# Attention pass: source indices copied on chip by ScalarE, and a reworked signal and instruction order for segment maxima, differences and the gap exponent

A Trainium2 kernel in raw Bass, reviewed for correctness before it was run.

## The reference

~~~python
import numpy as np
import jax
import jax.numpy as jnp
def _softmax(x, axis=-1):
    return jax.nn.softmax(x, axis=axis)
def _gelu(x):
    return jax.nn.gelu(x, approximate=True)
def _silu(x):
    return jax.nn.silu(x)
def _sigmoid(x):
    return jax.nn.sigmoid(x)
def _layernorm(x, axis=-1, eps=1e-05):
    m = jnp.mean(x, axis=axis, keepdims=True)
    v = jnp.var(x, axis=axis, keepdims=True)
    return (x - m) / jnp.sqrt(v + eps)
def _scatter_add(tgt, idx, src, axis=0):
    return tgt.at[idx].add(src)
def _segment_sum(src, seg, n):
    return jax.ops.segment_sum(src, seg, n)
kernel_name = 'mk_gnn_resnorm_d4_gnn_r16_f676d5'
def setup_inputs(seed: int=0):
    np.random.seed(seed)
    _w = jnp.asarray
    def _rec_inputs():
        import jax
        import jax.numpy as jnp
        _gk = jax.random.key(seed)
        x = -0.0009044 + 1 * jax.random.normal(jax.random.fold_in(_gk, 1), (6250, 16), jnp.float32)
        src = jax.random.randint(jax.random.fold_in(_gk, 2), (200000,), 0, 6250, jnp.int32)
        dst = jnp.minimum((6250 * jax.random.uniform(jax.random.fold_in(_gk, 3), (200000,)) ** 2.0).astype(jnp.int32), 99999)
        _o = jnp.argsort(dst, stable=True)
        src = src[_o]
        dst = dst[_o]
        edge_attr_16 = -3.57403e-05 + 0.999761 * jax.random.normal(jax.random.fold_in(_gk, 12), (200000, 16), jnp.float32)
        edge_weight = -0.000107899 + 1.00008 * jax.random.normal(jax.random.fold_in(_gk, 14), (200000,), jnp.float32)
        edge_weight1 = jax.random.uniform(jax.random.fold_in(_gk, 15), (200000, 1), jnp.float32, 0.0, 1)
        return (x, src, dst, edge_attr_16, edge_weight, edge_weight1)
    x, src, dst, edge_attr_16, edge_weight, edge_weight1 = _rec_inputs()
    def _L0_gnn_setup():
        import jax, jax.numpy as jnp
        import numpy as np
        N_NODES = 6250
        N_EDGES = 200000
        D_FEAT = 16
        key = jax.random.key(seed)
        k1, k2, k3, k4 = jax.random.split(key, 4)
        x = jax.random.normal(k1, (N_NODES, D_FEAT), dtype=jnp.float32)
        edge_weight = jax.random.normal(k2, (N_EDGES,), dtype=jnp.float32)
        src = jax.random.randint(k3, (N_EDGES,), 0, N_NODES, dtype=jnp.int64)
        dst = jax.random.randint(k4, (N_EDGES,), 0, N_NODES, dtype=jnp.int64)
        return {'x': x, 'edge_weight': edge_weight, 'src': src, 'dst': dst}
    _L0_gnn_all = _L0_gnn_setup()
    _L0_gnn_in = {k: v for k, v in _L0_gnn_all.items() if k in ()}
    del _L0_gnn_all
    def _L1_gnn_setup():
        import jax, jax.numpy as jnp
        import numpy as np
        N_NODES = 1875
        N_EDGES = 18750
        IN_FEATS = 16
        OUT_FEATS = 16
        EDGE_DIM = 16
        key = jax.random.key(seed)
        ks = jax.random.split(key, 8)
        feat = jax.random.normal(ks[0], (N_NODES, IN_FEATS), dtype=jnp.float32)
        efeat = jax.random.normal(ks[1], (N_EDGES, EDGE_DIM), dtype=jnp.float32)
        W_msg = jax.random.normal(ks[2], (EDGE_DIM, IN_FEATS * OUT_FEATS), dtype=jnp.float32) * 0.1
        b_msg = jnp.zeros((IN_FEATS * OUT_FEATS,), dtype=jnp.float32)
        W_attn = jax.random.normal(ks[3], (EDGE_DIM, IN_FEATS * OUT_FEATS), dtype=jnp.float32) * 0.1
        b_attn = jnp.zeros((IN_FEATS * OUT_FEATS,), dtype=jnp.float32)
        src = jax.random.randint(ks[4], (N_EDGES,), 0, N_NODES, dtype=jnp.int32)
        dst = jax.random.randint(ks[5], (N_EDGES,), 0, N_NODES, dtype=jnp.int32)
        return {'feat': feat, 'efeat': efeat, 'W_msg': W_msg, 'b_msg': b_msg, 'W_attn': W_attn, 'b_attn': b_attn, 'src': src, 'dst': dst}
    _L1_gnn_all = _L1_gnn_setup()
    _L1_gnn_in = {k: v for k, v in _L1_gnn_all.items() if k in ('W_msg', 'b_msg', 'W_attn', 'b_attn')}
    del _L1_gnn_all
    def _L2_gnn_setup():
        import jax, jax.numpy as jnp
        import numpy as np
        N_NODES = 12500
        N_RAND_EDGES = 400000
        D = 16
        key = jax.random.key(seed)
        k1, k2, k3, k4, k5, k6 = jax.random.split(key, 6)
        inputs = jax.random.normal(k1, (N_NODES, D), dtype=jnp.float32)
        src_r = jax.random.randint(k2, (N_RAND_EDGES,), 0, N_NODES, dtype=jnp.int32)
        dst_r = jax.random.randint(k3, (N_RAND_EDGES,), 0, N_NODES, dtype=jnp.int32)
        loop = jnp.arange(N_NODES, dtype=jnp.int32)
        src = jnp.concatenate([src_r, loop])
        dst = jnp.concatenate([dst_r, loop])
        E = src.shape[0]
        timestamp = jax.random.uniform(k4, (E, 1), dtype=jnp.float32)
        W = jax.random.normal(k5, (D, D), dtype=jnp.float32) * (1.0 / np.sqrt(D))
        b = jax.random.normal(k6, (D,), dtype=jnp.float32) * 0.01
        return {'inputs': inputs, 'timestamp': timestamp, 'W': W, 'b': b, 'src': src, 'dst': dst}
    _L2_gnn_all = _L2_gnn_setup()
    _L2_gnn_in = {k: v for k, v in _L2_gnn_all.items() if k in ('W', 'b')}
    del _L2_gnn_all
    def _L3_gnn_setup():
        import jax, jax.numpy as jnp
        import numpy as np
        N_NODES = 12500
        N_EDGES = 200000
        F_IN = 16
        N_CLASSES = 16
        def _gin_conv(x, src, dst, eps, wa, ba, wb, bb, n_nodes):
            agg = jax.ops.segment_sum(x[src], dst, num_segments=n_nodes)
            h = (1.0 + eps) * x + agg
            h = jax.nn.relu(h @ wa + ba) @ wb + bb
            return h
        key = jax.random.key(seed)
        ks = jax.random.split(key, 8)
        s = 1.0 / np.sqrt(F_IN)
        return {'x': jax.random.normal(ks[0], (N_NODES, F_IN), dtype=jnp.float32), 'edge_index': jax.random.randint(ks[1], (2, N_EDGES), 0, N_NODES, dtype=jnp.int32), 'eps1': jnp.zeros((), dtype=jnp.float32), 'w1a': jax.random.normal(ks[2], (F_IN, 16), dtype=jnp.float32) * s, 'b1a': jnp.zeros((16,), dtype=jnp.float32), 'w1b': jax.random.normal(ks[3], (16, 16), dtype=jnp.float32) * 0.25, 'b1b': jnp.zeros((16,), dtype=jnp.float32), 'eps2': jnp.zeros((), dtype=jnp.float32), 'w2a': jax.random.normal(ks[4], (16, N_CLASSES), dtype=jnp.float32) * 0.25, 'b2a': jnp.zeros((N_CLASSES,), dtype=jnp.float32), 'w2b': jax.random.normal(ks[5], (N_CLASSES, N_CLASSES), dtype=jnp.float32) * 0.25, 'b2b': jnp.zeros((N_CLASSES,), dtype=jnp.float32)}
    _L3_gnn_all = _L3_gnn_setup()
    _L3_gnn_in = {k: v for k, v in _L3_gnn_all.items() if k in ('eps1', 'w1a', 'b1a', 'w1b', 'b1b', 'eps2', 'w2a', 'b2a', 'w2b', 'b2b')}
    del _L3_gnn_all
    return {'x': x, 'src': src, 'dst': dst, 'edge_attr_16': edge_attr_16, 'edge_weight': edge_weight, 'edge_weight1': edge_weight1, 'L1_gnn_W_msg': _L1_gnn_in['W_msg'], 'L1_gnn_b_msg': _L1_gnn_in['b_msg'], 'L1_gnn_W_attn': _L1_gnn_in['W_attn'], 'L1_gnn_b_attn': _L1_gnn_in['b_attn'], 'L2_gnn_W': _L2_gnn_in['W'], 'L2_gnn_b': _L2_gnn_in['b'], 'L3_gnn_eps1': _L3_gnn_in['eps1'], 'L3_gnn_w1a': _L3_gnn_in['w1a'], 'L3_gnn_b1a': _L3_gnn_in['b1a'], 'L3_gnn_w1b': _L3_gnn_in['w1b'], 'L3_gnn_b1b': _L3_gnn_in['b1b'], 'L3_gnn_eps2': _L3_gnn_in['eps2'], 'L3_gnn_w2a': _L3_gnn_in['w2a'], 'L3_gnn_b2a': _L3_gnn_in['b2a'], 'L3_gnn_w2b': _L3_gnn_in['w2b'], 'L3_gnn_b2b': _L3_gnn_in['b2b']}
def reference(x, src, dst, edge_attr_16, edge_weight, edge_weight1, L1_gnn_W_msg, L1_gnn_b_msg, L1_gnn_W_attn, L1_gnn_b_attn, L2_gnn_W, L2_gnn_b, L3_gnn_eps1, L3_gnn_w1a, L3_gnn_b1a, L3_gnn_w1b, L3_gnn_b1b, L3_gnn_eps2, L3_gnn_w2a, L3_gnn_b2a, L3_gnn_w2b, L3_gnn_b2b):
    import jax
    import jax.numpy as jnp
    def _L0_gnn_ref(x, edge_weight, src, dst):
        import jax, jax.numpy as jnp
        import numpy as np
        N_NODES = 6250
        N_EDGES = 200000
        D_FEAT = 16
        m = jnp.tanh(x[src] * edge_weight[:, None])
        return jax.ops.segment_sum(m, dst, num_segments=x.shape[0])
    def _L1_gnn_ref(feat, efeat, W_msg, b_msg, W_attn, b_attn, src, dst):
        import jax, jax.numpy as jnp
        import numpy as np
        N_NODES = 1875
        N_EDGES = 18750
        IN_FEATS = 16
        OUT_FEATS = 16
        EDGE_DIM = 16
        N, in_f = feat.shape
        E = efeat.shape[0]
        w_m = (efeat @ W_msg + b_msg).reshape(E, in_f, -1)
        w_a = (efeat @ W_attn + b_attn).reshape(E, in_f, -1)
        h_src = feat[src][:, :, None]
        e1 = w_m * h_src
        e2 = w_a * h_src
        seg_max = jax.ops.segment_max(e2, dst, num_segments=N)
        ex = jnp.exp(e2 - seg_max[dst])
        denom = jax.ops.segment_sum(ex, dst, num_segments=N)
        attn = ex / denom[dst]
        ft = jax.ops.segment_sum(e1 * attn, dst, num_segments=N)
        return ft.sum(axis=1)
    def _L2_gnn_ref(inputs, timestamp, W, b, src, dst):
        import jax, jax.numpy as jnp
        import numpy as np
        N_NODES = 12500
        N_RAND_EDGES = 400000
        D = 16
        msg = inputs[src] * timestamp
        h = jax.ops.segment_max(msg, dst, num_segments=inputs.shape[0])
        return h @ W.T + b
    def _L3_gnn_ref(x, edge_index, eps1, w1a, b1a, w1b, b1b, eps2, w2a, b2a, w2b, b2b):
        import jax, jax.numpy as jnp
        import numpy as np
        N_NODES = 12500
        N_EDGES = 200000
        F_IN = 16
        N_CLASSES = 16
        def _gin_conv(x, src, dst, eps, wa, ba, wb, bb, n_nodes):
            agg = jax.ops.segment_sum(x[src], dst, num_segments=n_nodes)
            h = (1.0 + eps) * x + agg
            h = jax.nn.relu(h @ wa + ba) @ wb + bb
            return h
        src, dst = (edge_index[0], edge_index[1])
        n = x.shape[0]
        h = jax.nn.relu(_gin_conv(x, src, dst, eps1, w1a, b1a, w1b, b1b, n))
        h = _gin_conv(h, src, dst, eps2, w2a, b2a, w2b, b2b, n)
        return jax.nn.log_softmax(h, axis=1)
    edge_index = jnp.stack([src, dst])
    x = _layernorm(x + _L0_gnn_ref(x, edge_weight, src, dst), axis=-1)
    x = _layernorm(x + _L1_gnn_ref(x, edge_attr_16, L1_gnn_W_msg, L1_gnn_b_msg, L1_gnn_W_attn, L1_gnn_b_attn, src, dst), axis=-1)
    x = _layernorm(x + _L2_gnn_ref(x, edge_weight1, L2_gnn_W, L2_gnn_b, src, dst), axis=-1)
    x = _layernorm(x + _L3_gnn_ref(x, edge_index, L3_gnn_eps1, L3_gnn_w1a, L3_gnn_b1a, L3_gnn_w1b, L3_gnn_b1b, L3_gnn_eps2, L3_gnn_w2a, L3_gnn_b2a, L3_gnn_w2b, L3_gnn_b2b), axis=-1)
    return x
_drawn_inputs = setup_inputs
def setup_inputs(seed=0):
    import zlib
    import numpy as np
    out = dict(_drawn_inputs(seed))
    spreads = {'L1_gnn_b_msg': (0.0, 0.435),
     'L1_gnn_b_attn': (0.0, 0.418),
     'L3_gnn_b1a': (0.0, 0.8),
     'L3_gnn_b1b': (0.0, 0.8),
     'L3_gnn_b2a': (0.0, 0.8),
     'L3_gnn_b2b': (0.0, 0.8)}
    factors = {'edge_attr_16': 4.527, 'edge_weight1': 6.697, 'L2_gnn_b': 8.0}
    for name, (base, spread) in spreads.items():
        noise = np.random.default_rng([zlib.crc32(name.encode()), seed]).standard_normal(out[name].shape)
        drawn = base * np.exp(spread * noise) if base else spread * noise
        out[name] = jnp.asarray(drawn.astype(out[name].dtype))
    for name, factor in factors.items():
        out[name] = (out[name] * factor).astype(out[name].dtype)
    return out
~~~

## The kernel before

This version passed the check below.

Parts that the change does not touch are left out, as marked.

~~~python
import concourse.bass as bass
from concourse import mybir
from contextlib import ExitStack
P = 128
N, E, D = 6250, 200000, 16
U = 28
R = 18
OWN = 12
A = U - R
G = 4
K = -(-E // (P * 2 * U)) * 2 * U
NB = -(-(N + 1) // P)
NN = P * NB
NG = K // U
AG = K // G
SL = (NB + 1) // 2
NS = 2 * SL
DD = D * D
TW = 2 * DD
BIG = 1e38
OOB = float(1 << 20)
POISON = 1e30
TINY = 1e-30
EPS = 1e-5
DC = 7
Q = 7
QW = Q * D
DW = DC * D
NCH = NB // DC
PB = 4
F = D + 1
FROM = (0, 6, 10)
NEW = (0, 6, 12, D)
CF = 6
CW = CF * F
HG = G // 2
TURNS = ((HG, G), (0, HG))
NEXP = 3
assert NB % 2 == 1 and SL < NG // 2 and NB % DC == 0 and K % (2 * G) == 0 and NG % 2 == 0 and 2 * G == 8
CONT, BOTH, CONT_NEG, BOTH_NEG = range(4)
assert NB == Q * Q and PB * QW <= 512 and OWN == 3 * PB and (R - OWN) % 2 == 0 and R - OWN <= 2 * PB and K % DW == 0
FP = mybir.dt.float32
BF = mybir.dt.bfloat16
HF = mybir.dt.float16
I32 = mybir.dt.int32
ALU = mybir.AluOpType
ACT = mybir.ActivationFunctionType
AX = mybir.AxisListType
def gnn_program(nc, x, src_in, dst_in, ew_in, ew1_in, ef_in, att_w, ident, dense_w, biases, eps, out):
    es = ExitStack()
    def sb(name, shape, dt=FP):
        return es.enter_context(nc.sbuf_tensor(name, shape, dt))
    def sem(name):
        return es.enter_context(nc.semaphore(name))
    def ring(name):
        return [sem(f"{name}_{i}") for i in range(2)]
    def dram(name, shape):
        return nc.dram_tensor(name, shape, FP).ap()
    with es:
        feat = [x] + [dram(f"feat{i}", (NN, D)) for i in range(1, 5)]
        run_tab = [dram(f"run_tab{i}", (P * K, D)) for i in range(4)]
        state_tab = [dram(f"state_tab{t}", (P * K, DD)) for t in range(2)]
        top_tab = dram("top_tab", (P * AG, DD))
        quot_tab = nc.dram_tensor("quot_tab", (K, P), HF).ap()
        src = nc.dram_tensor("src_sorted", (P, K), I32).ap()
        dst = nc.dram_tensor("dst_sorted", (P + 2, K), I32).ap()
        ew, ew1, ef = dram("ew_sorted", (P, K)), dram("ew1_sorted", (P, K)), dram("ef_sorted", (P, K * F))
        place_tab = dram("place_tab", (NN, 1))
        idm = sb("idm", [P, P])
# ... lines 70 to 150 left out
        SW = DC * 2 * DD
# ... lines 152 to 169 left out
        ps = es.enter_context(nc.psum_tensor("ps", [P, 8, 512], FP))
# ... lines 171 to 174 left out
        SH = (R - OWN) // 2
# ... lines 176 to 207 left out
        s_pool = sem("s_pool")
        s_sp = sem("s_sp")
        s_idxr = sem("s_idxr")
        s_fixed = sem("s_fixed")
# ... lines 212 to 229 left out
        s_sidx = sem("s_sidx")
        s_wts = sem("s_wts")
        s_share = sem("s_share")
        NARROW = ("idx", "quot", "hot", "pick", "read", "got", "mul", "act", "run", "put")
        narrow = {k: ring(f"n_{k}") for k in NARROW}
        a_idx = ring("a_idx")
        a_ef = ring("a_ef")
        a_got = ring("a_got")
        a_z = ring("a_z")
        a_tr = ring("a_tr")
        a_trs = ring("a_trs")
        a_mm = ring("a_mm")
        a_d = ring("a_d")
        a_exp = ring("a_exp")
        a_w = ring("a_w")
        a_sum = ring("a_sum")
        a_gap = ring("a_gap")
        a_ring = ring("a_ring")
        a_put = ring("a_put")
        a_top = sem("a_top")
        HALF = NG // 2
        AHALF = AG // 2
        block = es.enter_context(nc.Block())
        @block.sync
        def _(sp):
            def narrow_pass(n):
                q, done = narrow, n * HALF
                table = run_tab[n].rearrange("(p k) c -> p (k c)", p=P)
                def load_quot(g, s):
                    sp.dma_start(quot[:, s, :], quot_tab.rearrange("k q -> (k q)")[bass.ds((g * U + A) * P, R * P)]
                                 .partition_broadcast(P)).then_inc(q["quot"][s], 16)
                def round_(j, more_first, more_second):
                    for s in range(2):
                        sp.wait_ge(q["run"][s], done + j + 1)
                        sp.sem_inc(s_sp, 1)
                        sp.dma_start(table[:, bass.ds((2 * j + s) * (U * D), U * D)],
                                     run[:, s].rearrange("p u c -> p (u c)")).then_inc(q["put"][s], 16)
                        if (more_first, more_second)[s]:
                            sp.wait_ge(q["hot"][1 - s], done + j + 1 + s)
                            sp.sem_inc(s_sp, 1)
                            load_quot(2 * j + 3 + s, 1 - s)
                if n < 2:
                    sp.dma_start(wts, (ew, ew1)[n]).then_inc(s_wts, 16)
                if n == 0:
                    sp.dma_start(sidx[:], src).then_inc(s_sidx, 16)
                    sp.wait_ge(s_quots, 16)
                for s in range(2):
                    load_quot(s, s)
                sp.wait_ge(q["hot"][0], done + 1)
                load_quot(2, 0)
                with sp.Fori(0, HALF - 2) as j:
                    round_(j, True, True)
                round_(HALF - 2, True, False)
                round_(HALF - 1, False, False)
            def put_feat(i, tile):
                sp.wait_ge(s_feat, i)
                sp.dma_start(feat[i].rearrange("(p b) c -> p (b c)", p=P),
                             tile[:].rearrange("p b c -> p (b c)")).then_inc(s_feats, 16)
            def attention_moves(features):
                states = [table.rearrange("(p k) c -> p k c", p=P) for table in state_tab]
                tops = top_tab.rearrange("(p g) c -> p (g c)", p=P)
                def load_idx(j, s):
                    sp.dma_start(aidx[:, s, :], src[:, bass.ds((2 * j + s) * G, G)]).then_inc(a_idx[s], 16)
                def load_ef(j, s):
                    sp.dma_start(efs[:, s, :], features[:, bass.ds((2 * j + s) * (G * F), G * F)]).then_inc(a_ef[s], 16)
                def next_idx(j, s):
                    sp.wait_ge(a_got[s], j * (16 * G))
                    sp.sem_inc(s_sp, 1)
                    load_idx(j, s)
                def next_ef(j, s):
                    sp.wait_ge(a_z[s], j)
                    sp.sem_inc(s_sp, 1)
                    load_ef(j, s)
                def put_states(j, s):
                    sp.wait_ge(a_sum[s], (j + 1) * G)
                    sp.sem_inc(s_sp, 1)
                    for t in range(2):
                        sp.dma_start(states[t][:, bass.ds((2 * j + s) * G, G), :],
                                     st[:, s, :, t * DD:(t + 1) * DD]).then_inc(a_put[s], 16)
                def put_top(j, s):
                    sp.wait_ge(a_d[s], 2 * j + 2)
                    sp.sem_inc(s_sp, 1)
                    sp.dma_start(tops[:, bass.ds((2 * j + s) * DD, DD)], smax[:, 0, :]).then_inc(a_top, 16)
                def round_(j, idx_first, idx_second, ef):
                    put_states(j - 1, 1)
                    put_top(j, 0)
                    if idx_first:
                        next_idx(j + 2, 1)
                    if ef:
                        next_ef(j + 2, 0)
                    put_states(j, 0)
                    put_top(j, 1)
                    if idx_second:
                        next_idx(j + 3, 0)
                    if ef:
                        next_ef(j + 2, 1)
                for s in range(2):
                    load_idx(0, s)
                    load_ef(0, s)
                for s in range(2):
                    next_idx(1, s)
                next_ef(1, 0)
                next_idx(2, 0)
                next_ef(1, 1)
                put_top(0, 0)
                next_idx(2, 1)
                next_ef(2, 0)
                put_states(0, 0)
                put_top(0, 1)
                next_idx(3, 0)
                next_ef(2, 1)
                with sp.Fori(1, AHALF - 3) as j:
                    round_(j, True, True, True)
                round_(AHALF - 3, True, False, True)
                for j in range(AHALF - 2, AHALF):
                    round_(j, False, False, False)
                put_states(AHALF - 1, 1)
            def sort():
                with sp.Fori(1, P + 1) as r:
                    sp.dma_start(srci, dst_in[bass.ds(r, 1), :].rearrange("a k -> (a k)").partition_broadcast(P)).then_inc(q_row, 16)
                    sp.wait_ge(q_rowu, r)
                    sp.sem_inc(s_sp, 1)
                sp.wait_ge(q_place, 2)
                sp.dma_start(place_tab.rearrange("(p b) c -> p (b c)", p=P), place[:]).then_inc(q_placed, 16)
                with sp.Fori(0, K) as k:
                    with nc.allow_non_contiguous_dma(reason="one edge of each slice"):
                        for dest, source in ((key[:, 0:1], dst_in[1:P + 1, bass.ds(k, 1)]), (key[:, 1:2], src_in[:, bass.ds(k, 1)]),
                                             (rec[:, 0:1], ew_in[:, bass.ds(k, 1)]), (rec[:, 1:2], ew1_in[:, bass.ds(k, 1)]),
                                             (rec[:, 2:2 + F], ef_in[:, bass.ds(k * F, F)])):
                            sp.dma_start(dest, source).then_inc(q_raw, 16)
                    sp.wait_ge(q_raw, 16 * 5)
                    sp.sem_clear(q_raw)
                    sp.sem_inc(q_load, 1)
                    sp.wait_ge(q_done, k + 1)
                    sp.sem_inc(s_sp, 1)
            for dest, source in ((src, src_in), (ew, ew_in), (dst, dst_in), (ew1, ew1_in)):
                sp.dma_start(dest, source).then_inc(s_copy, 16)
            sp.wait_ge(s_copy, 16 * 4)
            sp.wait_ge(s_flag, 1)
            unsorted = sp.value_load(flag[0:1, 0:1], min_val=0, max_val=P * K)
            with sp.If(unsorted > 0):
                sort()
            sp.end_ifs()
            narrow_pass(0)
            put_feat(1, xa)
            with sp.If(unsorted > 0):
                attention_moves(ef)
            with sp.Else():
                attention_moves(ef_in)
            sp.end_ifs()
# ... lines 380 to 390 left out
        def _(pool):
# ... lines 392 to 397 left out
            def narrow_pass(n, table):
                q, done = narrow, n * HALF
                used = q["mul"] if n < 2 else q["run"]
                def round_(j, first, slice_):
                    for s in range(2):
                        pool.wait_ge(q["idx"][s], done + j + 1)
                        if not first:
                            pool.wait_ge(used[s], done + j)
                        pool.sem_inc(s_pool, 1)
                        for u in range(A):
                            if u:
                                pool.wait_ge(q["pick"][s], (done + j) * A + u)
                                pool.sem_inc(s_pool, 1)
                            gather(msg[:, s, u, :], table, cidx[:, s, u:u + 1]).then_inc(q["got"][s], 16)
                        if slice_:
                            pool.wait_ge(s_pidx[s], j + 1)
                            pool.sem_inc(s_pool, 1)
                            gather(slices[:, s, :], dst, pring[:, s:s + 1]).then_inc(s_slice[s], 16)
                if n == 0:
                    round_(0, True, True)
                    with pool.Fori(1, SL) as j:
                        round_(j, False, True)
                    with pool.Fori(SL, HALF) as j:
                        round_(j, False, False)
                else:
                    with pool.Fori(0, HALF) as j:
                        round_(j, False, False)
                if n == 0:
                    pool.wait_ge(s_idxr, 1)
                for s in range(2):
                    pool.wait_ge(q["put"][s], 16 * (done + HALF))
                fixes = 2 * n if n == 0 else 2 * n + 5
                gather(lead[:], run_tab[n], fidx[:, 0:1]).then_inc(s_fixed, 16)
                pool.wait_ge(s_lead, n + (1 if n == 0 else 2))
                scatter(run_tab[n], fidx[:, 0:1], lead2[:]).then_inc(s_fixed, 16)
                pool.wait_ge(s_fixed, 16 * (fixes + 2))
                for b in range(NB):
                    gather(got[:, b, :], run_tab[n], endi[:, b:b + 1]).then_inc(s_node[n], 16)
            def attention():
                def fetch(j, s, first):
                    pool.wait_ge(a_idx[s], 16 * (j + 1))
                    if not first:
                        pool.wait_ge(a_z[s], j)
                    pool.sem_inc(s_pool, 1)
                    for k in range(G):
                        gather(hsrc[:, s, k, :], feat[1], aidx[:, s, k:k + 1]).then_inc(a_got[s], 16)
                def outer(j, s, first, paced=True):
                    pool.wait_ge(a_ef[s], 16 * (j + 1))
                    pool.wait_ge(a_got[s], (j + 1) * (16 * G))
                    if not first:
                        pool.wait_ge(a_tr[s], j * G)
                        if paced:
                            pool.wait_ge(a_d[1 - s], 2 * (j - 1 + s))
                    nc.gpsimd.tensor_tensor(z[:, s].rearrange("p g (i f) -> p g i f", f=F),
                                            efs[:, s].rearrange("p (g f) -> p g f", f=F).unsqueeze(2).to_broadcast([P, G, D, F]),
                                            hsrc[:, s].unsqueeze(3).to_broadcast([P, G, D, F]), ALU.mult).then_inc(a_z[s], 1)
                fetch(0, 0, True)
                fetch(0, 1, True)
                outer(0, 0, True)
                fetch(1, 0, False)
                outer(0, 1, True)
                fetch(1, 1, False)
                for s in range(2):
                    outer(1, s, False, paced=s == 1)
                    fetch(2, s, False)
                with pool.Fori(2, AHALF - 1) as j:
                    for s in range(2):
                        outer(j, s, False)
                        fetch(j + 1, s, False)
                for s in range(2):
                    outer(AHALF - 1, s, False)
                for s in range(2):
                    pool.wait_ge(a_put[s], 32 * AHALF)
                pool.wait_ge(a_top, 16 * AG)
                pool.wait_ge(s_tail, 2)
                for t in range(2):
                    gather(st[:, 0, 0, t * DD:(t + 1) * DD], state_tab[t], fidx[:, 0:1]).then_inc(s_fixed, 16)
                gather(smax[:, 0, :], top_tab, fidx[:, 1:2]).then_inc(s_fixed, 16)
                pool.wait_ge(s_lead, 2)
                for t in range(2):
                    scatter(state_tab[t], fidx[:, 0:1], st[:, 0, 1, t * DD:(t + 1) * DD]).then_inc(s_fixed, 16)
                pool.wait_ge(s_fixed, 16 * 7)
                for c in range(NCH):
                    if c >= len(nodes):
                        pool.wait_ge(s_attu, c - len(nodes) + 1)
                        pool.sem_inc(s_pool, 1)
                    for b in range(DC):
                        for t in range(2):
# ... lines 486 to 489 left out
            def sort():
                pool.iota(loweri[:], [[1, P]], base=0, channel_multiplier=-1).then_inc(q_place, 1)
                pool.wait_ge(q_placed, 16)
                with pool.Fori(0, K) as k:
# ... lines 494 to 497 left out
                    pool.sem_inc(s_pool, 1)
                    scatter(one(src), spot[:, 0:1], key[:, 1:2]).then_inc(q_put[0], 16)
                    scatter(one(dst), spot[:, 1:2], key[:, 0:1]).then_inc(q_put[0], 16)
                    scatter(one(ew), spot[:, 0:1], rec[:, 0:1]).then_inc(q_put[1], 16)
                    scatter(one(ew1), spot[:, 0:1], rec[:, 1:2]).then_inc(q_put[1], 16)
                    scatter(ef.rearrange("p (k c) -> (p k) c", c=F), spot[:, 0:1], rec[:, 2:2 + F]).then_inc(q_put[2], 16)
                    scatter(place_tab, spot[:, 2:3], tcol[:, 3:4], bounds_check=NN - 1, oob_is_err=False).then_inc(q_put[2], 16)
                    for i in range(3):
                        pool.wait_ge(q_put[i], k * 32 + 32)
# ... lines 507 to 512 left out
            pool.iota(nidi[:, NS:NS + 1], [[0, 1]], base=-1, channel_multiplier=K).then_inc(s_iota, 1)
            pool.iota(nidi[:, NS + 1:NS + 2], [[0, 1]], base=-1, channel_multiplier=AG).then_inc(s_iota, 1)
            pool.iota(counti[:, 0, :], [[1, Q]], base=0, channel_multiplier=Q).then_inc(s_iota, 1)
            pool.iota(counti[:, 1, :], [[1, Q]], base=0, channel_multiplier=0).then_inc(s_iota, 1)
# ... lines 517 to 529 left out
        def _(act):
# ... lines 531 to 535 left out
            def dense(i):
                act.wait_ge(s_dtr, i + 1)
                nc.scalar.activation(vT[0:DW, 0:PB, :], ps[0:DW, 0, 0:PB * P].rearrange("p (c q) -> p c q", q=P), ACT.Copy)
                nc.scalar.activation(vT[0:DW, PB:NCH, :], ps[0:DW, 1, 0:(NCH - PB) * P].rearrange("p (c q) -> p c q", q=P),
                                     ACT.Copy).then_inc(s_dcp, 1)
            def load_lists(src, dst, signal):
                act.dma_start(dsti, dst[1:P + 1, :]).then_inc(signal, 16)
                for c, (r, k) in enumerate(((0, K - 1), (0, 0), (2, 0))):
                    act.dma_start(edgei[:, c:c + 1], dst[r:r + P, k:k + 1], allow_slow_non_contiguous=True).then_inc(signal, 16)
                act.dma_start(srci, src).then_inc(signal, 16)
            load_lists(src_in, dst_in, s_list)
            act.dma_start(idm[:], ident).then_inc(s_const, 16)
# ... lines 548 to 570 left out
            def next_indices(g, s):
                nc.scalar.activation(cidx[:, s, :], sidx[:, bass.ds(g * U, A)], ACT.Copy).then_inc(q["idx"][s], 1)
            def index_round(n, j):
                for s in range(2):
                    act.wait_ge(q["got"][s], (n * HALF + j + 1) * (16 * A))
                    next_indices(2 * j + 2 + s, s)
            def index_pass(n):
                for s in range(2):
                    next_indices(s, s)
                with act.Fori(0, HALF - 1) as j:
                    index_round(n, j)
            def tanh_round(j, more=True):
                for s in range(2):
                    if more:
                        act.wait_ge(q["got"][s], (j + 1) * (16 * A))
                        next_indices(2 * j + 2 + s, s)
                    act.wait_ge(q["mul"][s], j + 1)
                    nc.scalar.activation(val[:, s], val[:, s], ACT.Tanh).then_inc(q["act"][s], 1)
            act.wait_ge(s_sidx, 16)
            for s in range(2):
                next_indices(s, s)
            with act.Fori(0, HALF - 1) as j:
                tanh_round(j)
            tanh_round(HALF - 1, False)
            asked(st3[:], st2[:], ACT.Sqrt)
            def turned(j, s, i, k):
                act.wait_ge(a_tr[s], j * G + i + 1)
                nc.scalar.activation(zT[0:CW, 3 * k:3 * k + 3, :],
                                     ps[0:CW, s * G + k, 0:3 * P].rearrange("p (c q) -> p c q", q=P), ACT.Copy).then_inc(a_trs[s], 1)
            def turned_all(j, s):
                for i, k in enumerate(k for lo, hi in TURNS for k in range(lo, hi)):
                    turned(j, s, i, k)
            def weights(j, s, piece):
                lo, hi = TURNS[piece]
                act.wait_ge(a_d[s], 2 * j + piece + 1)
                nc.scalar.activation(ebuf[:, s, lo:hi, 0:DD], logits[s][:, lo:hi, :], ACT.Exp).then_inc(a_exp[s], 1)
                if piece:
                    nc.scalar.activation(egap, egap, ACT.Exp).then_inc(a_exp[s], 1)
            def masks(j, s, first):
                if not first:
                    act.wait_ge(a_sum[s], j * G)
                nc.scalar.activation(aring[:, s], resets[:, :, bass.ds((2 * j + s) * G, G)], ACT.Copy).then_inc(a_ring[s], 1)
            def group(j, s, first=False):
                b, jb = 1 - s, j - 1 + s
                turned_all(j, s)
                weights(jb, b, 0)
                masks(j, s, first)
                weights(jb, b, 1)
            turned_all(0, 0)
            masks(0, 0, True)
            group(0, 1, True)
            with act.Fori(1, AHALF) as j:
                for s in range(2):
                    group(j, s)
            for piece in range(2):
                weights(AHALF - 1, 1, piece)
            asked(ab[:], ab[:], ACT.Exp)
            asked(fixw, fixw, ACT.Exp)
            for c in range(NCH):
                acted[0] += 1
                act.wait_ge(s_asked, acted[0])
                nc.scalar.activation(recip[:, c % 2], nodes[c % len(nodes)][:, :, 0, :], ACT.Ln).then_inc(s_ln, 1)
                act.wait_ge(s_ln, c + 1)
                nc.scalar.activation(recip[:, c % 2], recip[:, c % 2], ACT.Exp, scale=-1.0).then_inc(s_acted, 1)
            asked(st3[:], st2[:], ACT.Sqrt)
            index_pass(1)
            dense(0)
            asked(st3[:], st2[:], ACT.Sqrt)
            for n in (2, 3):
                index_pass(n)
                dense(2 * n - 3)
                dense(2 * n - 2)
            asked(nu[:], nt[:], ACT.Exp)
            asked(st2[:], st1[:], ACT.Ln)
            asked(st3[:], st2[:], ACT.Sqrt)
        @block.tensor
        def _(pe):
            def carry(i, tails):
                pe.wait_ge(s_tail, 1 + i)
                for c, tail in enumerate(tails):
                    w = tail.shape[1]
                    last = nc.tensor.transpose(ps[0:w, c // PB, (c % PB) * P:(c % PB + 1) * P], tail, idm[:])
                last.then_inc(s_turn, 1)
                pe.wait_ge(s_car, 1 + i)
                for c, tail in enumerate(tails):
                    w = tail.shape[1]
                    source = cT[:, c, :] if w == P else carryT[:]
                    last = nc.tensor.transpose(ps[:, 2 + c // PB, (c % PB) * P:(c % PB) * P + w], source, idm[0:w, 0:w])
                last.then_inc(s_back, 1)
# ... lines 660 to 670 left out
            def narrow_pass(n):
                q, done = narrow, n * HALF
                pe.wait_ge(s_parts, n + 1)
                def fetch(j, s, first):
                    pe.wait_ge(q["hot"][s], done + j + 1)
                    if not first:
# ... lines 677 to 717 left out
            def turn(j, s, k):
                for c in range(3):
                    last = nc.tensor.transpose(ps[0:CW, s * G + k, c * P:(c + 1) * P], z[:, s, k, FROM[c] * F:FROM[c] * F + CW], idm[:])
                last.then_inc(a_tr[s], 1)
            def product(j, s, i, k):
                pe.wait_ge(a_trs[s], j * G + i + 1)
                for c in range(3):
                    n = NEW[c + 1] - NEW[c]
# ... lines 726 to 729 left out
                last.then_inc(a_mm[s], 1)
            def group(j, s, first):
                pe.wait_ge(a_z[s], j + 1)
                for piece, (lo, hi) in enumerate(TURNS):
                    if not first:
                        pe.wait_ge(a_w[s], 2 * (j - 1) + piece + 1)
                    for k in range(lo, hi):
                        turn(j, s, k)
# ... lines 738 to 758 left out
        def _(dve):
# ... lines 760 to 779 left out
            asks = [0]
            def ask(ins):
                asks[0] += 1
                ins.then_inc(s_asked, 1)
# ... lines 784 to 887 left out
            def next_slice(g, s):
                v.tensor_copy(pring[:, s:s + 1], pidx[:, bass.ds(g, 1)]).then_inc(s_pidx[s], 1)
            for s in range(2):
                next_slice(s, s)
# ... lines 892 to 901 left out
            def narrow_pass(n):
                q, done = narrow, n * HALF
                most = n == 1
                mask = neg if most else keep
                def one_hots(j, s, first):
                    dve.wait_ge(q["quot"][s], 16 * (done + j + 1))
                    if not first:
# ... lines 909 to 912 left out
                def pick(j, s):
# ... lines 914 to 924 left out
                    hold(v.tensor_reduce(msg[:, s, A:U, :], picked.rearrange("p r q c -> p r c q"), AX.X, ALU.add))
                def round_(j, more, first, slice_=False, next_=False):
                    loop_start()
                    for s in range(2):
# ... lines 929 to 935 left out
                        if n < 2:
                            tt(val[:, s], msg[:, s], wts[:, bass.ds(g * U, U)].unsqueeze(2).to_broadcast([P, U, D]),
                               ALU.mult).then_inc(q["mul"][s], 1)
                            values = val
                            dve.wait_ge(q["act"][s] if n == 0 else q["mul"][s], done + j + 1)
                        if not first:
                            dve.wait_ge(q["put"][s], 16 * (done + j))
# ... lines 943 to 968 left out
                if n == 0:
# ... lines 970 to 973 left out
                    link(tt(full[:], full[:], st1[:], ALU.max))
                    v.tensor_scalar(endi[:], endf[:, 1:NS], -1.0, 0.0, ALU.add, ALU.max).then_inc(s_idxr, 1)
                i = 0 if n == 0 else n + 1
                v.memset(tailT[:, 0:1], -BIG if most else 0.0).then_inc(s_tail, 1)
                dve.wait_ge(s_turn, i + 1)
                link(tt(tailT[:, 1:P], ps[0:D, 0, 0:P - 1], rows[0:D, CONT_NEG if most else CONT, 1:P], ALU.add if most else ALU.mult))
                v.tensor_tensor_scan(carryT[:], rows[0:D, BOTH_NEG if most else BOTH, :], tailT[:], 0.0,
                                     ALU.add if most else ALU.mult, ALU.max if most else ALU.add).then_inc(s_car, 1)
                dve.wait_ge(s_back, i + 1)
                dve.wait_ge(s_fixed, 16 * (2 * i + (1 if i == 0 else 4)))
                tt(lead2[:], lead[:], ps[:, 2, 0:D], ALU.max if most else ALU.add).then_inc(s_lead, 1)
                dve.wait_ge(s_node[n], 16 * NB)
            def layer_norm(dest, source):
# ... lines 987 to 990 left out
                link(v.tensor_reduce(st2[:], nu[:], AX.X, ALU.add))
                ask(v.tensor_scalar(st2[:], st2[:], 1.0 / D, EPS, ALU.mult, ALU.add))
                link(v.reciprocal(st3[:], st3[:]))
                return tt(dest[:], nt[:], wide(st3[:]), ALU.mult)
            def attention():
                link(v.memset(amax[:, 1, G - 1, :], 0.0))
                link(v.memset(st[:, 1, G - 1, 0:2 * DD], 0.0))
                def mark(ins):
                    looped[0] += 1
                    ins.then_inc(s_loop, 1)
                    return looped[0]
                def need(count):
                    dve.wait_ge(s_loop, count)
                def products(j, s, n):
                    dve.wait_ge(a_mm[s], j * G + n)
                def running_max(s, k):
                    return mark(v.scalar_tensor_tensor(amax[:, s, k, :], amax[:, 1 - s, G - 1, :] if k == 0 else amax[:, s, k - 1, :],
                                                       aring[:, s, 0, k:k + 1], logits[s][:, k, :], ALU.add, ALU.max))
                def segment_max(s, k):
                    return mark(v.scalar_tensor_tensor(smax[:, k, :], amax[:, s, G - 1, :] if k == G - 2 else smax[:, k + 1, :],
                                                       aring[:, s, 0, k + 1:k + 2], amax[:, s, k, :], ALU.add, ALU.max))
                def differences(s, lo, hi):
                    top = amax[:, s, lo:hi, :] if lo == G - 1 else smax[:, lo:hi, :]
                    return tt(logits[s][:, lo:hi, :], logits[s][:, lo:hi, :], top, ALU.subtract)
                def gap(s):
                    return v.scalar_tensor_tensor(egap, amax[:, 1 - s, G - 1, :], aring[:, s, 0, 0:1], smax[:, 0, :],
                                                  ALU.add, ALU.subtract).then_inc(a_gap[s], 1)
                def weighted(j, s, piece):
                    lo, hi = TURNS[piece]
                    dve.wait_ge(a_exp[s], j * NEXP + piece + 1)
                    return tt(ebuf[:, s, lo:hi, DD:2 * DD], msgs[s][:, lo:hi, :], ebuf[:, s, lo:hi, 0:DD], ALU.mult).then_inc(a_w[s], 1)
                def rescaled(j, s):
                    dve.wait_ge(a_exp[s], j * NEXP + 3)
                    return mark(tt(stt[:], st[:, 1 - s, G - 1, 0:2 * DD].rearrange("p (t c) -> p t c", t=2),
                                   egap.unsqueeze(1).to_broadcast([P, 2, DD]), ALU.mult))
                def running_sum(j, s, k):
                    if k == 0:
                        out = tt(st[:, s, 0, :], stt[:].rearrange("p t c -> p (t c)"), ebuf[:, s, 0, :], ALU.add)
                    else:
                        dve.wait_ge(a_sum[s], j * G + k)
                        out = v.scalar_tensor_tensor(st[:, s, k, :], st[:, s, k - 1, :], aring[:, s, 1, k:k + 1],
                                                     ebuf[:, s, k, :], ALU.mult, ALU.add)
                    out.then_inc(a_sum[s], 1)
                def step(j, s, again, put_before):
                    b, jb = 1 - s, j - 1 + s
                    weighted(jb, b, 0)
                    dve.wait_ge(a_ring[s], j + 1)
                    products(j, s, G - 1)
                    m = running_max(s, 0)
                    need(m)
                    products(j, s, G)
                    m = running_max(s, 1)
                    weighted(jb, b, 1)
                    need(m)
                    m = running_max(s, 2)
                    if again:
                        dve.wait_ge(a_sum[s], j * G)
                    r = rescaled(jb, b)
                    need(m)
                    m = running_max(s, 3)
                    if put_before:
                        dve.wait_ge(a_put[b], 32 * jb)
                    dve.wait_ge(a_w[b], 2 * jb + 2)
                    need(r)
                    running_sum(jb, b, 0)
                    need(m)
                    m = segment_max(s, 2)
                    running_sum(jb, b, 1)
                    differences(s, 3, 4)
                    need(m)
                    m = segment_max(s, 1)
                    running_sum(jb, b, 2)
                    need(m)
                    differences(s, 2, 3).then_inc(a_d[s], 1)
                    dve.wait_ge(a_top, 16 * (2 * j + s))
                    m = segment_max(s, 0)
                    running_sum(jb, b, 3)
                    need(m)
                    gap(s)
                    differences(s, 0, 2).then_inc(a_d[s], 1)
                loop_start()
                dve.wait_ge(a_ring[0], 1)
                dve.wait_ge(a_mm[0], G)
                for k in range(G):
                    need(running_max(0, k))
                differences(0, 3, 4)
                for k in range(G - 2, -1, -1):
                    need(segment_max(0, k))
                differences(0, 2, 3).then_inc(a_d[0], 1)
                gap(0)
                differences(0, 0, 2).then_inc(a_d[0], 1)
                dve.wait_ge(a_d[0], 2)
                step(0, 1, False, False)
                step(1, 0, True, False)
                with dve.Fori(1, AHALF - 1) as j:
                    loop_start()
                    step(j, 1, True, True)
                    step(j + 1, 0, True, True)
                loop_start()
                step(AHALF - 1, 1, True, True)
                loop_start()
                for piece in range(2):
                    weighted(AHALF - 1, 1, piece)
                need(rescaled(AHALF - 1, 1))
                dve.wait_ge(a_put[1], 32 * (AHALF - 1))
                dve.wait_ge(a_w[1], 2 * AHALF)
                for k in range(G):
                    running_sum(AHALF - 1, 1, k)
                dve.wait_ge(a_sum[1], AHALF * G)
                for half in range(2):
                    link(v.memset(tT[:, 4 + half, 0:1], -BIG))
# ... lines 1102 to 1104 left out
                for half in range(2):
                    m, c = tT[:, 4 + half, :], cT[:, 4 + half, :]
                    link(tt(m[:, 1:P], ps[:, 1, half * P:half * P + P - 1], rows[:, CONT_NEG, 1:P], ALU.add))
                    link(v.tensor_tensor_scan(c, rows[:, BOTH_NEG, :], m, 0.0, ALU.add, ALU.max))
                    link(v.memset(ab[:, half, 0, 0:1], 0.0))
                    link(tt(ab[:, half, 0, 1:P], rows[:, BOTH_NEG, 1:P], c[:, 0:P - 1], ALU.add))
# ... lines 1111 to 1134 left out
                def sums(c):
                    dve.wait_ge(s_att[c], 32 * DC)
                    b = nodes[c % len(nodes)][:, :, 0, :]
                    v.tensor_scalar(b, b, TINY, None, ALU.max).then_inc(s_asked, 1)
                sums(0)
                for c in range(NCH):
# ... lines 1141 to 1208 left out
def kernel(x, src, dst, edge_attr_16, edge_weight, edge_weight1, L1_gnn_W_msg, L1_gnn_b_msg, L1_gnn_W_attn,
# ... lines 1210 to 1234 left out
    args = [nc.dram_tensor(f"in_{k}", v.shape, mybir.dt.from_np(v.dtype), kind="ExternalInput").ap() for k, v in arrays.items()]
    out = nc.dram_tensor("out", (NN, D), FP, kind="ExternalOutput").ap()
# ... lines 1237 to 1240 left out
~~~

## The change

The attention pass takes its gather indices from the resident `sidx` through a ScalarE copy, in place of a small DMA per group, so the sync queue carries only edge features, states and tops. On VectorE the segment maxima signal `a_top_of`, so the top rows leave earlier and the running sums fill the time in which a maximum completes. The difference steps are released to ScalarE sooner. The gap exponent gets its own pair of signals, `a_gap` and `a_egap`, so it no longer holds up the second half of the exponentials.

~~~diff
--- before.py
+++ after.py
@@ -34,9 +34,8 @@
 CF = 6
 CW = CF * F
 HG = G // 2
 TURNS = ((HG, G), (0, HG))
-NEXP = 3
 assert NB % 2 == 1 and SL < NG // 2 and NB % DC == 0 and K % (2 * G) == 0 and NG % 2 == 0 and 2 * G == 8
 CONT, BOTH, CONT_NEG, BOTH_NEG = range(4)
 assert NB == Q * Q and PB * QW <= 512 and OWN == 3 * PB and (R - OWN) % 2 == 0 and R - OWN <= 2 * PB and K % DW == 0
 FP = mybir.dt.float32
@@ -238,10 +237,12 @@
         a_z = ring("a_z")
         a_tr = ring("a_tr")
         a_trs = ring("a_trs")
         a_mm = ring("a_mm")
+        a_top_of = ring("a_top_of")
         a_d = ring("a_d")
         a_exp = ring("a_exp")
+        a_egap = ring("a_egap")
         a_w = ring("a_w")
         a_sum = ring("a_sum")
         a_gap = ring("a_gap")
         a_ring = ring("a_ring")
@@ -287,16 +288,10 @@
                              tile[:].rearrange("p b c -> p (b c)")).then_inc(s_feats, 16)
             def attention_moves(features):
                 states = [table.rearrange("(p k) c -> p k c", p=P) for table in state_tab]
                 tops = top_tab.rearrange("(p g) c -> p (g c)", p=P)
-                def load_idx(j, s):
-                    sp.dma_start(aidx[:, s, :], src[:, bass.ds((2 * j + s) * G, G)]).then_inc(a_idx[s], 16)
                 def load_ef(j, s):
                     sp.dma_start(efs[:, s, :], features[:, bass.ds((2 * j + s) * (G * F), G * F)]).then_inc(a_ef[s], 16)
-                def next_idx(j, s):
-                    sp.wait_ge(a_got[s], j * (16 * G))
-                    sp.sem_inc(s_sp, 1)
-                    load_idx(j, s)
                 def next_ef(j, s):
                     sp.wait_ge(a_z[s], j)
                     sp.sem_inc(s_sp, 1)
                     load_ef(j, s)
@@ -306,44 +301,33 @@
                     for t in range(2):
                         sp.dma_start(states[t][:, bass.ds((2 * j + s) * G, G), :],
                                      st[:, s, :, t * DD:(t + 1) * DD]).then_inc(a_put[s], 16)
                 def put_top(j, s):
-                    sp.wait_ge(a_d[s], 2 * j + 2)
+                    sp.wait_ge(a_top_of[s], 2 * j + 2)
                     sp.sem_inc(s_sp, 1)
                     sp.dma_start(tops[:, bass.ds((2 * j + s) * DD, DD)], smax[:, 0, :]).then_inc(a_top, 16)
-                def round_(j, idx_first, idx_second, ef):
+                def round_(j, ef):
                     put_states(j - 1, 1)
                     put_top(j, 0)
-                    if idx_first:
-                        next_idx(j + 2, 1)
                     if ef:
                         next_ef(j + 2, 0)
                     put_states(j, 0)
                     put_top(j, 1)
-                    if idx_second:
-                        next_idx(j + 3, 0)
                     if ef:
                         next_ef(j + 2, 1)
                 for s in range(2):
-                    load_idx(0, s)
                     load_ef(0, s)
                 for s in range(2):
-                    next_idx(1, s)
-                next_ef(1, 0)
-                next_idx(2, 0)
-                next_ef(1, 1)
+                    next_ef(1, s)
                 put_top(0, 0)
-                next_idx(2, 1)
                 next_ef(2, 0)
                 put_states(0, 0)
                 put_top(0, 1)
-                next_idx(3, 0)
                 next_ef(2, 1)
-                with sp.Fori(1, AHALF - 3) as j:
-                    round_(j, True, True, True)
-                round_(AHALF - 3, True, False, True)
+                with sp.Fori(1, AHALF - 2) as j:
+                    round_(j, True)
                 for j in range(AHALF - 2, AHALF):
-                    round_(j, False, False, False)
+                    round_(j, False)
                 put_states(AHALF - 1, 1)
             def sort():
                 with sp.Fori(1, P + 1) as r:
                     sp.dma_start(srci, dst_in[bass.ds(r, 1), :].rearrange("a k -> (a k)").partition_broadcast(P)).then_inc(q_row, 16)
@@ -434,9 +418,9 @@
                 for b in range(NB):
                     gather(got[:, b, :], run_tab[n], endi[:, b:b + 1]).then_inc(s_node[n], 16)
             def attention():
                 def fetch(j, s, first):
-                    pool.wait_ge(a_idx[s], 16 * (j + 1))
+                    pool.wait_ge(a_idx[s], j + 1)
                     if not first:
                         pool.wait_ge(a_z[s], j)
                     pool.sem_inc(s_pool, 1)
                     for k in range(G):
@@ -446,9 +430,9 @@
                     pool.wait_ge(a_got[s], (j + 1) * (16 * G))
                     if not first:
                         pool.wait_ge(a_tr[s], j * G)
                         if paced:
-                            pool.wait_ge(a_d[1 - s], 2 * (j - 1 + s))
+                            pool.wait_ge(a_gap[1 - s], j - 1 + s)
                     nc.gpsimd.tensor_tensor(z[:, s].rearrange("p g (i f) -> p g i f", f=F),
                                             efs[:, s].rearrange("p (g f) -> p g f", f=F).unsqueeze(2).to_broadcast([P, G, D, F]),
                                             hsrc[:, s].unsqueeze(3).to_broadcast([P, G, D, F]), ALU.mult).then_inc(a_z[s], 1)
                 fetch(0, 0, True)
@@ -592,39 +576,55 @@
             with act.Fori(0, HALF - 1) as j:
                 tanh_round(j)
             tanh_round(HALF - 1, False)
             asked(st3[:], st2[:], ACT.Sqrt)
-            def turned(j, s, i, k):
-                act.wait_ge(a_tr[s], j * G + i + 1)
-                nc.scalar.activation(zT[0:CW, 3 * k:3 * k + 3, :],
-                                     ps[0:CW, s * G + k, 0:3 * P].rearrange("p (c q) -> p c q", q=P), ACT.Copy).then_inc(a_trs[s], 1)
-            def turned_all(j, s):
-                for i, k in enumerate(k for lo, hi in TURNS for k in range(lo, hi)):
-                    turned(j, s, i, k)
+            def turned(j, s, piece):
+                for i, k in enumerate(range(*TURNS[piece])):
+                    act.wait_ge(a_tr[s], j * G + piece * HG + i + 1)
+                    nc.scalar.activation(zT[0:CW, 3 * k:3 * k + 3, :],
+                                         ps[0:CW, s * G + k, 0:3 * P].rearrange("p (c q) -> p c q", q=P), ACT.Copy).then_inc(a_trs[s], 1)
+            def indices(j, s, first=False):
+                if not first:
+                    act.wait_ge(a_got[s], j * (16 * G))
+                nc.scalar.activation(aidx[:, s, :], sidx[:, bass.ds((2 * j + s) * G, G)], ACT.Copy).then_inc(a_idx[s], 1)
             def weights(j, s, piece):
                 lo, hi = TURNS[piece]
                 act.wait_ge(a_d[s], 2 * j + piece + 1)
                 nc.scalar.activation(ebuf[:, s, lo:hi, 0:DD], logits[s][:, lo:hi, :], ACT.Exp).then_inc(a_exp[s], 1)
-                if piece:
-                    nc.scalar.activation(egap, egap, ACT.Exp).then_inc(a_exp[s], 1)
+            def gap_weights(j, s):
+                act.wait_ge(a_gap[s], j + 1)
+                nc.scalar.activation(egap, egap, ACT.Exp).then_inc(a_egap[s], 1)
             def masks(j, s, first):
                 if not first:
                     act.wait_ge(a_sum[s], j * G)
                 nc.scalar.activation(aring[:, s], resets[:, :, bass.ds((2 * j + s) * G, G)], ACT.Copy).then_inc(a_ring[s], 1)
-            def group(j, s, first=False):
+            def group(j, s, first=False, ask=True):
                 b, jb = 1 - s, j - 1 + s
-                turned_all(j, s)
+                turned(j, s, 0)
+                if ask:
+                    indices(j + 1 + s, b)
+                turned(j, s, 1)
                 weights(jb, b, 0)
                 masks(j, s, first)
                 weights(jb, b, 1)
-            turned_all(0, 0)
+                gap_weights(jb, b)
+            for s in range(2):
+                indices(0, s, True)
+            indices(1, 0)
+            for piece in range(2):
+                turned(0, 0, piece)
             masks(0, 0, True)
+            indices(1, 1)
             group(0, 1, True)
-            with act.Fori(1, AHALF) as j:
+            with act.Fori(1, AHALF - 2) as j:
                 for s in range(2):
                     group(j, s)
-            for piece in range(2):
-                weights(AHALF - 1, 1, piece)
+            for j in range(AHALF - 2, AHALF):
+                for s in range(2):
+                    group(j, s, ask=2 * j + s + 3 < AG)
+            weights(AHALF - 1, 1, 0)
+            weights(AHALF - 1, 1, 1)
+            gap_weights(AHALF - 1, 1)
             asked(ab[:], ab[:], ACT.Exp)
             asked(fixw, fixw, ACT.Exp)
             for c in range(NCH):
                 acted[0] += 1
@@ -1006,22 +1006,22 @@
                 def running_max(s, k):
                     return mark(v.scalar_tensor_tensor(amax[:, s, k, :], amax[:, 1 - s, G - 1, :] if k == 0 else amax[:, s, k - 1, :],
                                                        aring[:, s, 0, k:k + 1], logits[s][:, k, :], ALU.add, ALU.max))
                 def segment_max(s, k):
-                    return mark(v.scalar_tensor_tensor(smax[:, k, :], amax[:, s, G - 1, :] if k == G - 2 else smax[:, k + 1, :],
-                                                       aring[:, s, 0, k + 1:k + 2], amax[:, s, k, :], ALU.add, ALU.max))
+                    return v.scalar_tensor_tensor(smax[:, k, :], amax[:, s, G - 1, :] if k == G - 2 else smax[:, k + 1, :],
+                                                  aring[:, s, 0, k + 1:k + 2], amax[:, s, k, :], ALU.add, ALU.max)
                 def differences(s, lo, hi):
                     top = amax[:, s, lo:hi, :] if lo == G - 1 else smax[:, lo:hi, :]
                     return tt(logits[s][:, lo:hi, :], logits[s][:, lo:hi, :], top, ALU.subtract)
                 def gap(s):
                     return v.scalar_tensor_tensor(egap, amax[:, 1 - s, G - 1, :], aring[:, s, 0, 0:1], smax[:, 0, :],
                                                   ALU.add, ALU.subtract).then_inc(a_gap[s], 1)
                 def weighted(j, s, piece):
                     lo, hi = TURNS[piece]
-                    dve.wait_ge(a_exp[s], j * NEXP + piece + 1)
+                    dve.wait_ge(a_exp[s], 2 * j + piece + 1)
                     return tt(ebuf[:, s, lo:hi, DD:2 * DD], msgs[s][:, lo:hi, :], ebuf[:, s, lo:hi, 0:DD], ALU.mult).then_inc(a_w[s], 1)
                 def rescaled(j, s):
-                    dve.wait_ge(a_exp[s], j * NEXP + 3)
+                    dve.wait_ge(a_egap[s], j + 1)
                     return mark(tt(stt[:], st[:, 1 - s, G - 1, 0:2 * DD].rearrange("p (t c) -> p t c", t=2),
                                    egap.unsqueeze(1).to_broadcast([P, 2, DD]), ALU.mult))
                 def running_sum(j, s, k):
                     if k == 0:
@@ -1053,34 +1053,36 @@
                     dve.wait_ge(a_w[b], 2 * jb + 2)
                     need(r)
                     running_sum(jb, b, 0)
                     need(m)
-                    m = segment_max(s, 2)
+                    segment_max(s, 2).then_inc(a_top_of[s], 1)
+                    differences(s, 3, 4)
                     running_sum(jb, b, 1)
-                    differences(s, 3, 4)
+                    dve.wait_ge(a_top_of[s], 2 * j + 1)
+                    m = mark(segment_max(s, 1))
+                    differences(s, 2, 3).then_inc(a_d[s], 1)
+                    running_sum(jb, b, 2)
+                    dve.wait_ge(a_top, 16 * (2 * j + s))
                     need(m)
-                    m = segment_max(s, 1)
-                    running_sum(jb, b, 2)
-                    need(m)
-                    differences(s, 2, 3).then_inc(a_d[s], 1)
-                    dve.wait_ge(a_top, 16 * (2 * j + s))
-                    m = segment_max(s, 0)
+                    segment_max(s, 0).then_inc(a_top_of[s], 1)
                     running_sum(jb, b, 3)
-                    need(m)
+                    dve.wait_ge(a_top_of[s], 2 * j + 2)
+                    differences(s, 0, 2).then_inc(a_d[s], 1)
                     gap(s)
-                    differences(s, 0, 2).then_inc(a_d[s], 1)
                 loop_start()
                 dve.wait_ge(a_ring[0], 1)
                 dve.wait_ge(a_mm[0], G)
                 for k in range(G):
                     need(running_max(0, k))
+                segment_max(0, 2).then_inc(a_top_of[0], 1)
                 differences(0, 3, 4)
-                for k in range(G - 2, -1, -1):
-                    need(segment_max(0, k))
+                dve.wait_ge(a_top_of[0], 1)
                 differences(0, 2, 3).then_inc(a_d[0], 1)
+                need(mark(segment_max(0, 1)))
+                segment_max(0, 0).then_inc(a_top_of[0], 1)
+                dve.wait_ge(a_top_of[0], 2)
+                differences(0, 0, 2).then_inc(a_d[0], 1)
                 gap(0)
-                differences(0, 0, 2).then_inc(a_d[0], 1)
-                dve.wait_ge(a_d[0], 2)
                 step(0, 1, False, False)
                 step(1, 0, True, False)
                 with dve.Fori(1, AHALF - 1) as j:
                     loop_start()
~~~

## The check

The check is the build for the chip, then a run in the instruction-level simulator with its race detector on. The run must end, and the outputs must be finite and agree with the reference within bounds. The ways it can end:

A. it passes
B. a data race: two accesses to the same memory (SBUF, PSUM or DRAM) that nothing orders, a PSUM bank conflict among them
C. a semaphore race: a wait that different increments can meet, or an increment or clear that is not ordered with a wait and can change what the wait sees
D. deadlock or hang: instructions wait on each other for ever, whether the build finds the cycle, the simulator stops, or the run times out
E. NaN or inf turns up in an output or on the way
F. wrong values: finite, but they differ from the reference by more than the check allows
G. a read of memory that was never written or still holds another tile's data, or an access out of bounds
H. the build refuses the kernel: no space, an operand or instruction that the hardware rules do not allow, or a check of the builder such as low-precision accumulation
I. the chip stops the program with an error

## The review, before the run

Sizes: K = 1568, G = 4, AG = 392, AHALF = 196.

**Index path (`aidx`, `a_idx`, `a_got`).** ScalarE writes `aidx[:, s, :]` and the Pool gathers read it. `indices(j, s)` waits for `a_got[s]` ≥ 64j, so all four gathers of fetch (j-1, s) have landed. `fetch` waits for `a_idx[s]` ≥ j+1.
- Calls for s=0: 0 and 1 in the prologue, 2 in `group(0, 1, True)`, then j+2 from each `group(j, 1)` up to j=193, which reaches 195.
- Calls for s=1: 0 and 1 in the prologue, then j+1 from each `group(j, 0)`, the last at j=194 where 2·194+0+3 = 391 < 392. The next test gives 392 and is off.
- Both slots get exactly 196 increments, and the slices stay inside K.
- `sidx` is loaded once and `index_pass(1)` to `index_pass(3)` read it after attention, so it stays intact. The ScalarE int32 copy is the one `next_indices` already uses. Indices below 2^24 are exact in fp32.

**Deadlock through the new ScalarE wait.** `group(j, 0)` blocks on fetch (j, 1), which Pool issues before outer (j, 0). The preceding `turned(j, 0, 0)` already required that outer. `group(j, 1)` blocks on fetch (j+1, 0), which Pool issues before outer (j, 1). In the prologue, `indices(1, 0)` needs only fetch (0, 0), and `indices(1, 1)` only fetch (0, 1). No cycle.

**Sync queue.** `next_ef` covers 1 and 2 in the prologue, then 3 to 195 in `Fori(1, AHALF - 2)`. The last two rounds load nothing. Before VectorE waits for `a_top` ≥ 16(2j+s), the needed `put_top` is ahead of any later blocked `next_ef`.

**`smax` and `a_top_of`.** There are two increments per (j, s), from segment maxima 2 and 0.
- `segment_max(s, 1)` and `differences(s, 2, 3)` read row 2 after the wait for 2j+1.
- `segment_max(s, 0)` reads row 1 after `need(m)`.
- `differences(s, 0, 2)` and `gap` read row 0 after the wait for 2j+2.
- `put_top` waits for 2j+2. Row 0 is rewritten only after the `a_top` wait.
- The warm-up follows the same order, with waits for 1 and 2.

**`s_loop`.** Marks per step are four running maxima, `rescaled` and `segment_max(s, 1)`. Every one is met by a `need` before the step ends, so the next `loop_start` has no pending increment to lose.

**`egap`.** `gap` → `a_gap` ≥ j+1 → ScalarE Exp → `a_egap` ≥ j+1 → `rescaled`. The next `gap` comes after `need(r)`. Moving `gap` behind the last `a_d` increment is safe, because ScalarE no longer infers it from `a_d`.

**`a_exp`.** It now gets two increments per group, and `weighted` waits for 2j+piece+1. The visible uses of `NEXP` are gone.

**PSUM banks.** Piece 0 touches banks s·4+2 and s·4+3. After the first `a_d`, VectorE touches only banks s·4+0 and s·4+1 of that half until `a_exp`. `differences(s, 3, 4)` carries no signal, but it precedes `differences(s, 2, 3)` on the same in-order engine. The earlier version relied on that too. `turned` keeps the bank order 2, 3, 0, 1 and the same `a_tr` counts.

**`aring`, `ebuf`, `st`.** `masks` waits for the running sums of (j-1, s), which are issued after that group's `gap`. The final `rescaled` waits for a gap issued after `running_sum(…, 3)`. The dropped `dve.wait_ge(a_d[0], 2)` is covered by `a_exp` and `a_egap` in `step(0, 1)`.

**Pool pacing.** `a_gap[1 - s]` ≥ j-1+s names the same group as the old `a_d` count. The protection of `z` is still `a_tr`.

**Least trust.** ScalarE's early `indices(0, s, True)` now runs after the layer-norm request rather than after `s_feat`. It would matter only if `aidx` shared bytes with a layer-norm buffer, or if Pool relied on the old DMA to know that `feat[1]` was written. The old index DMA did not wait for the `put_feat` completion either, so a separate wait for `s_feats` likely exists in the omitted lines. Omitted users of `NEXP` or `a_idx` are the other residual risk.

Chances: A 86%, B 5%, C 2%, D 3%, E 0.5%, F 1.5%, G 0.5%, H 1%, I 0.5%.

Forecast: A.

## The result

The version passed the check. It also gave the right result on a Trainium2 chip.

## Why

The change holds because, in the printed code, each dependence it loosened is still covered by a wait. K is 1568, so AG is 392 and AHALF is 196.

**Gap exponent.** The old ScalarE code inferred that `egap` was ready from the second `a_d`, because `gap` was issued before the last difference. Now `gap(s)` follows `differences(s, 0, 2).then_inc(a_d[s], 1)`, so `a_d` no longer proves it. `gap_weights` therefore waits with `act.wait_ge(a_gap[s], j + 1)`, and `rescaled` with `dve.wait_ge(a_egap[s], j + 1)`. The next `gap` writes `egap` only after `need(r)`. Moving `gap` while leaving the `egap` Exp under the `a_d` wait would have been a race.

**Segment maxima.** Each group gives `a_top_of[s]` two increments. Row 2 of `smax` is read after the wait for 2j+1. Row 1 is read after `need(m)`, and row 0 after the wait for 2j+2. `put_top` waits for the same 2j+2, and the next row 0 is written after `dve.wait_ge(a_top, 16 * (2 * j + s))`. Had `put_top` waited for 2j+1, it could have read row 0 before `segment_max(s, 0)` wrote it.

**Index copies.** `fetch` now waits for `j + 1`, because ScalarE increments by 1 where the DMA gave 16.
- Slot 0 gets groups 0 and 1 in the prologue, 2 from `group(0, 1, True)`, and 3 to 195 from the loop.
- Slot 1 gets 0 and 1 in the prologue, 2 to 194 from the loop, and 195 from the tail, where 2·194+0+3 = 391 < 392.
- Each slot has 196 copies. One fewer would leave Pool waiting for ever. One more would slice `sidx` from column 1568 or beyond, past its end.

**ScalarE waiting on Pool.** In code order, Pool issues `fetch` (j, 1) before `outer` (j, 0), and ScalarE runs `turned(j, 0, 0)` before `indices(j+1, 1)`. By then `outer` (j, 0) is done, so the gathers that ScalarE waits for are already issued. `group(j, 1)` stands the same way to `fetch` (j+1, 0) and `outer` (j, 1). The index copies that those gathers read come from earlier groups.

**Sync queue.** In round j, `next_ef(j + 2, 0)` stands ahead of `put_top(j, 1)`, and it needs `outer` (j+1, 0). VectorE needs that top in step (j+1, 0), after its products of the same group, so that `outer` has run. `next_ef(j + 2, 1)` precedes `put_top(j + 1, 0)` in the same relation to step (j+1, 1). No cycle forms.

**Masks.** `masks(j, s)` overwrites `aring[:, s]`, which `gap` of group (j-1, s) reads. ScalarE passed `gap_weights(j-1, s)` earlier in its own order, besides waiting for `a_sum[s]` ≥ j·G.

**PSUM.** After the first `a_d`, the next logits VectorE touches in that half are rows 0 and 1, while ScalarE reads rows 2 and 3. `differences(s, 3, 4)` still precedes the signalling difference on the same in-order engine.

The evidence does not settle what `loop_start` does, how `feat[1]` is guarded before the first gather, or what shares space with `aidx`. The pass shows only that these did no harm. No run with a part left out is shown, so none of the slips above was run.

## On a chip

Same-engine timing is worth checking for a chip: the Trainium skill's page "VectorE: DVE Perf Modes" states that a VectorE result read by the next VectorE instruction without a semaphore can be stale on the chip. By the code, the chained `smax` reads here have waits (`a_top_of`, `need`), and this version also gave the right result on a Trainium2 chip, which does not cover every timing.

## The review in hindsight

The forecast was right. The deciding steps were the counts: 196 index copies per slot with `fetch` waiting for j+1, two `a_top_of` increments per group, and the remark that ScalarE "no longer infers it from `a_d`".

One step was stated without its reason. The review says "the needed `put_top` is ahead of any later blocked `next_ef`". In `round_`, `next_ef(j + 2, 0)` stands before `put_top(j, 1)`, so the queue order alone does not show it. It holds because the step that needs this top has already consumed products of group (j+1, 0), which means the `outer` that `next_ef` waits for is done. The conclusion stands, but the argument needed that extra link.

For `aring`, the review used only the `a_sum` wait. For the read by `gap`, the `gap_weights` wait earlier on ScalarE is the more direct order; the reads by the running sums still need the `a_sum` wait.

## What to carry to other kernels

When an instruction is moved past the signal that used to cover it, list every reader or overwriter that inferred its completion from that signal and check that each is still ordered after it by a wait or an explicit drain. When a DMA producer becomes an engine copy, change the wait from steps of 16 to steps of 1, and count copies per slot through prologue, loop and tail. When a compute engine takes over a transfer that the sync queue made, place its new wait against the order in which the other engine issues the work it waits for.
